# A change to a kernel

A Trainium2 kernel in raw Bass. Each change is traced through the code before it is run; then its result is given, and at the end why.

## The inputs

From the reference program:

~~~python
kernel_name = 'mk_audio_tower_d2_tok_audfeat1024_r4_413e8f'
~~~

The reference program's inputs, by name, type and shape:

~~~text
x: float32 [8, 128, 256]
L0_tok_W: float32 [256, 128]
L0_tok_b: float32 [256]
L0_attn_Wq: float32 [256, 256]
L0_attn_Wk: float32 [256, 256]
L0_attn_Wv: float32 [256, 256]
L0_attn_Wo: float32 [256, 256]
L0_attn_bo: float32 [256]
L0_ffn_gate_w: float32 [8, 256]
L0_ffn_gate_b: float32 [8]
L0_ffn_w1: float32 [8, 256, 1024]
L0_ffn_b1: float32 [8, 1024]
L0_ffn_w2: float32 [8, 1024, 256]
L0_ffn_b2: float32 [8, 256]
L1_attn_ln_gamma: float32 [256]
L1_attn_ln_beta: float32 [256]
L1_attn_Wq: float32 [256, 256]
L1_attn_bq: float32 [256]
L1_attn_Wk: float32 [256, 256]
L1_attn_bk: float32 [256]
L1_attn_Wv: float32 [256, 256]
L1_attn_bv: float32 [256]
L1_attn_Wo: float32 [256, 256]
L1_attn_bo: float32 [256]
L1_attn_mu: float32 [1, 1, 1, 1]
L1_ffn_weight: float32 [256, 256]
L1_ffn_bias: float32 [256]
~~~

## The kernel

This version passes the check below. Parts that the changes do not touch are left out, as marked.

~~~python
from contextlib import ExitStack
import concourse.bass as bass
from concourse import mybir
F32 = mybir.dt.float32
BF16 = mybir.dt.bfloat16
I32 = mybir.dt.int32
U32 = mybir.dt.uint32
U8 = mybir.dt.uint8
U16 = mybir.dt.uint16
ALU = mybir.AluOpType
ACT = mybir.ActivationFunctionType
AX = mybir.AxisListType.X
P = 128
B, C_IN, T = 8, 128, 256
D, HEADS = 256, 16
DH = D // HEADS
QT = T // P
TILES = B * QT
TOKENS = TILES * P
DC = D // P
EXPERTS, HID = 8, 1024
HC = HID // P
TOPK = 2
PAIRS = HEADS // 2
MOE_TILES = (TOKENS * TOPK + EXPERTS * (P - 1)) // P
# ... lines 26 to 30 left out
FP8_MAX = 448.0
# ... lines 32 to 39 left out
EARLY_TILES, EARLY_BATCHES = 8, 5
# ... lines 41 to 50 left out
def stages(batch, first, last):
    return not isinstance(batch, int) or first <= batch <= last
# ... lines 53 to 59 left out
def tower_kernel(nc, a, out):
    with ExitStack() as ctx:
        def sb(name, shape, dt):
            return ctx.enter_context(nc.sbuf_tensor(name, shape, dt))
        def sem(name):
            return ctx.enter_context(nc.semaphore(name))
        h = sb("h", [P, TILES, D], F32)
        ident = sb("ident", [P, P], F32)
        identb = sb("identb", [P, P], BF16)
# ... lines 69 to 72 left out
        w1T = sb("w1T", [P, 4, DC, D], F32)
        fqT = sb("fqT", [P, DC, D], BF16)
# ... lines 75 to 78 left out
        bo1 = sb("bo1", [P, D], F32)
# ... lines 80 to 84 left out
        before = sb("before", [P, P], BF16)
# ... lines 86 to 133 left out
        def carve(shape, dt, size):
            n = size
            for s in shape:
                n *= s
            start = used[0]
            used[0] = start + (n + 31) // 32 * 32
            assert used[0] <= ARENA, used[0]
            v = arena[:, start:start + n].bitcast(dt)
            if len(shape) == 2:
                v = v.rearrange("p (a b) -> p a b", a=shape[0])
            if len(shape) == 3:
                v = v.rearrange("p (a b c) -> p a b c", a=shape[0], b=shape[1])
            if len(shape) == 4:
                v = v.rearrange("p (a b c d) -> p a b c d", a=shape[0], b=shape[1], c=shape[2])
            return v
# ... lines 149 to 189 left out
        stackq1, stackk1 = [carve([HEADS, T], BF16, 2)], [carve([HEADS, T], BF16, 2)]
        n_xh = carve([QT, D], F32, 4)
        n_xT = carve([DC, T], F32, 4)
        n_qkp = [carve([3, DC, T], BF16, 2) for _ in range(2)]
        n_qkr = [carve([DC, T], F32, 4) for _ in range(2)]
        n_vaug = carve([2, QT, HEADS, 32], F32, 4)
        n_oa = carve([4, T], F32, 4)
        n_rr = carve([QT, HEADS], F32, 4)
        n_mom = carve([2, QT, 2], F32, 4)
# ... lines 199 to 205 stand in the diff
        slot_b = carve([TOPK * TILES, EXPERTS], F32, 4)
        slot_s = carve([4, TOPK * TILES], F32, 4)
        n_y = w0T[:, 0:TOPK]
        w8 = w0T[:, TOPK]
        w8e = w0T[:, TOPK + 1]
        n_onat = w0T[:, TOPK]
        n_oT = w0T[:, TOPK + 1]
        w8q = tok_wT[:].bitcast(BF16).rearrange("p (c d) -> p c d", c=DC)
        used[0] = 0
        first = carve([2, PAIRS, 2, 512], F32, 4)
# ... lines 216 to 218 left out
        x3 = carve([TILES, D], F32, 4)
        assert used[0] <= PREPARED
        used[0] = 0
        amax_x = carve([1], F32, 4)
        scale_x = carve([1], F32, 4)
        scale_i = carve([1], F32, 4)
        scale_o = carve([1], F32, 4)
        scale_up = carve([1], F32, 4)
# ... lines 227 to 230 left out
        f_qT = carve([2, DC, T], BF16, 2)
        f_o = carve([2, DC, T], BF16, 2)
        f_out = carve([2, QT, D], F32, 4)
        psum = ctx.enter_context(nc.psum_tensor("psum", [P, 8, 512], F32))
        area = [psum[:, 0:2, :], psum[:, 2:4, :]]
        pv_out = psum[:, 4:6, :].rearrange("p a (b t) -> p (a b) t", b=2)
        misc = [psum[:, 6, :], psum[:, 7, :]]
        turned = psum[:, 4:6, :]
        early_place = psum[:, 6, 0:EXPERTS]
        early_kept = psum[:, 6, EXPERTS:2 * EXPERTS]
        early_cand = psum[:, 6, P:P + EARLY_TILES]
        turned_max = psum[:, 4, :].bitcast(BF16)
        plan_place = psum[:, 6, 4 * EXPERTS:5 * EXPERTS]
        plan_tiles = psum[:, 6, 5 * EXPERTS:6 * EXPERTS]
        plan_cand = psum[:, 6, P:P + MOE_TILES - EARLY_TILES]
        xg = nc.dram_tensor("xg", (EXPERTS * CAP, D), F32, kind="Internal").ap()
        yg = nc.dram_tensor("yg", (SLOTS, D), F32, kind="Internal").ap()
        names = """w_tok w_heads w_in settle consts ones_done wT_mm wT_done
            xs_done scans_done ew_done tok_mm h0_done stat1 mv1 veps1 rstd1 xh_done xT_mm xT_done
# ... lines 250 to 266 left out
        S = {n: sem(n) for n in names}
        x_in = [sem(f"x_in{u}") for u in range(2)]
        LAST = B - 1
# ... lines 270 to 292 left out
        def load_tile(sp, i):
            r = sp.value_load(tile_row[0:1, i:i + 1], min_val=0, max_val=EXPERTS * CAP - P)
            sp.dma_start(xt_in[:, i % 2], xg[bass.ds(r, P), :]).then_inc(x_ld[i % 2], 16)
        def zero_tails(eng, experts):
            eng.wait_ge(S["set_done"], 1)
            eng.wait_ge(S["p_step"], COUNT_STEP)
            eng.wait_ge(S["zfill"], 16)
            for e in experts:
                n = eng.value_load(cnt[0:1, e:e + 1], min_val=0, max_val=TOKENS)
                eng.dma_start(xg[bass.ds(n + e * CAP, P), :], zeros[:]).then_inc(S["zfill"], 16)
        EARLY_VALID, EARLY_GRID, EARLY_READ, EARLY_E, EARLY_STEPS = 1, 5, 8, 9, 11
        COUNT_STEP, VALID_STEP, GRID_STEP, TILE_E_STEP = 12, 14, 17, 20
        LATE_LOADS = 17 * 16
        WT_STEPS = 10
        PLAN_STEPS = 22
        PLACE_STEPS = 22
# ... lines 309 to 315 stand in the diff
        GRID = 1.5 * UP * 2.0 ** -6
        W8_TILE = 8
        w8_am = psum[:, 5, 0:P]
        w8_turn = psum[:, 5, D:2 * D].bitcast(BF16)
        y_bank = psum[:, 4, 0:D]
        x_bank = psum[:, 7, 0:D]
        def quantised(dve, link, x, scale, y, e, t):
            link(dve.tensor_scalar(y, x, scale, FP8_MAX, ALU.mult, ALU.min))
            link(dve.tensor_single_scalar(e, y.bitcast(I32), EXPONENT, op=ALU.bitwise_and))
            link(dve.tensor_scalar(e.bitcast(F32), e.bitcast(F32), 2.0 ** -6, ROUNDER, ALU.max, ALU.mult))
# ... lines 326 to 331 left out
        def all_batches(iteration):
            for b in range(0, B + 2):
                iteration(b, b % 2, b // 2)
# ... lines 335 to 340 left out
        def products_made(eng, b, p):
            if p < 0:
                b, p = b - 1, p + PAIRS
            wait(eng, S["prodD"], PAIRS * b + p + 1)
        HALF = HC // 2
        with nc.Block() as block:
            @block.sync
            def _(sp):
# ... lines 349 to 351 left out
                def spread_row(dst, name, landed):
                    sp.dma_start(dst[:], row(a[name]).to_broadcast(list(dst.shape))).then_inc(landed, 16)
# ... lines 354 to 395 left out
                def iteration(b, u, k):
# ... lines 397 to 467 left out
                def iteration(b, u, k):
                    if stages(b + 1, 0, LAST):
                        spread(b + 1, 1 - u, 0, 0, S["n_qh"], S["n_stkq"])
                        spread(b + 1, 1 - u, 0, 1, S["n_kh"], S["n_stkk"])
                        spread(b + 1, 1 - u, 1, 0, S["n_qm"], S["n_stkq"])
                        spread(b + 1, 1 - u, 1, 1, S["n_km"], S["n_stkk"])
                        spread(b + 1, 1 - u, 2, 0, S["n_ql"], S["n_stkq"])
                        spread(b + 1, 1 - u, 2, 1, S["n_kl"], S["n_stkk"])
# ... lines 476 to 482 left out
            def _(pool):
# ... lines 484 to 510 left out
                def norm_scale(b, n, got, s_eps, s_rstd):
                    pool.wait_ge(got, QT * (b + 1))
                    settled(pool)
                    pool.tensor_scalar(veps[:, n, :], mv[:, n, :, 1], LN_EPS, None, ALU.add).then_inc(s_eps, 1)
                    pool.wait_ge(s_eps, b + 1)
                    pool.tensor_tensor(rstd[:, n, :], veps[:, n, :], half_exp[:], ALU.pow).then_inc(s_rstd, 1)
                def iteration(b, u, k):
                    if stages(b - 1, 0, LAST):
# ... lines 519 to 522 left out
                        pool.tensor_tensor(v, v, bo0[:].rearrange("p (o d) -> p o d", o=1).to_broadcast([P, QT, D]),
                                           ALU.add).then_inc(S["hbo_done"], 1)
# ... lines 525 to 537 left out
                def scale1(b, n, got, s_eps, s_rstd):
                    pool.wait_ge(got, QT * (b + 1))
                    settled(pool)
                    scale, shift = (1.0 + LN1_EPS, LN_EPS * LN1_EPS) if n == 0 else (1.0, LN_EPS)
                    pool.tensor_scalar(n_veps[:, n, :], n_mom[:, n, :, 1], scale, shift, ALU.mult, ALU.add).then_inc(s_eps, 1)
                    pool.wait_ge(s_eps, b + 1)
                    pool.tensor_tensor(n_rs[:, n, :], n_veps[:, n, :], half_exp[:], ALU.pow).then_inc(s_rstd, 1)
                def gather(b):
                    done = min(EARLY_TILES + 2 * EXPERTS, MOE_TILES) if b == 0 else min(2 * EXPERTS * (b + 1), MOE_TILES)
                    pool.wait_ge(S["place_step"], PLACE_STEPS)
                    for u in range(2):
                        pool.wait_ge(y_st[u], 16 * ((done + 1 - u) // 2))
                    wait(pool, S["comb_done"], 4 * b)
                    for c in range(TOPK):
                        for q in range(QT):
                            pool.indirect_dma_start(
                                out=n_y[:, c, q, :], out_offset=None, in_=yg[0:done * P, :],
                                in_offset=bass.IndirectOffsetOnAxis(ap=pos[:, c, b * QT + q:b * QT + q + 1], axis=0)
                            ).then_inc(y_in[b % 2], 16)
                def biased_h(b):
                    pool.wait_ge(S["n_xh"], QT * (b + 1))
# ... lines 559 to 581 stand in the diff
                gather(2)
                all_batches(iteration)
            @block.scalar
            def _(act):
                def weight_copy(n):
                    src = psum[:, n % 4, :].rearrange("p (k o) -> p k o", o=P)
                    w = (w0T, w1T)[n // 4][:, n % 4].rearrange("p c (j o) -> p (c j) o", o=P)
# ... lines 589 to 592 left out
                    act.activation(w, src, ACT.Copy, scale=DH ** -0.5 if n % 4 == 0 else 1.0).then_inc(S["wT_done"], 1)
                def late_copies():
# ... lines 595 to 597 left out
                    act.copy(gate_wT[:].rearrange("p c e -> p (c e)"), psum[:, 5, 0:DC * EXPERTS]).then_inc(S["wT_done"], 1)
                    act.copy(b1T[:].rearrange("p c e -> p (c e)"), psum[:, 5, P:P + HC * EXPERTS]).then_inc(S["wT_done"], 1)
                    act.wait_ge(S["w_in"], LATE_LOADS)
                    act.mul(cols[:, 2, :], cols[:, 2, :], DH ** -0.5).then_inc(S["wT_done"], 1)
# ... lines 602 to 607 left out
                def iteration(b, u, k):
# ... lines 609 to 611 left out
                    if stages(b + 1, 0, LAST):
                        act.wait_ge(S["xT_mm"], b + 2)
                        wait(act, S["v_mm"], b + 1)
                        act.copy(xT.rearrange("p c t -> p (c t)"), misc[1]).then_inc(S["xT_done"], 1)
                    if stages(b - 2, 0, LAST):
                        act.wait_ge(S["xt2_mm"], b - 1)
                        act.copy(x2T.rearrange("p c t -> p (c t)"), misc[0]).then_inc(S["xt2_done"], 1)
                    if stages(b + 1, 0, LAST):
                        act.wait_ge(S["k_mm"], b + 2)
                        wait(act, S["stk_k"], 16 * SLOTS6 * (b + 1))
                        act.copy(qkp[1][:, 0].rearrange("p c t -> p (c t)"), misc[1]).then_inc(S["kh_done"], 1)
                    if stages(b - 1, 0, LAST):
                        act.wait_ge(S["ot2_mm"], b)
                        wait(act, S["wo_mm"], b - 1)
                        act.copy(oT.rearrange("p c t -> p (c t)"), turned[:, 1, :]).then_inc(S["oT_done"], 1)
# ... lines 627 to 680 left out
                def second_part(b, which, got, done):
                    act.wait_ge(got, b + 1)
                    act.copy(n_qkp[which][:, 1], n_qkr[which]).then_inc(done, 1)
# ... lines 684 to 688 left out
                def tile(i, u):
# ... lines 690 to 702 left out
                    if has(i + 2):
                        act.wait_ge(S["tx_mm"], i + 3)
                        wait(act, S["l1_hi"], i + 1)
                        act.copy(xtT[:, u].rearrange("p c t -> p (c t)"), x_bank).then_inc(S["xtT_done"], 1)
# ... lines 707 to 712 left out
                    if i == W8_TILE + 4:
                        act.wait_ge(S["w8_mm"], 2)
                        act.copy(fqT[:].rearrange("p c t -> p (c t)"), w8_turn).then_inc(S["w8_done"], 1)
# ... lines 716 to 726 left out
                def copied_oa(b):
                    act.wait_ge(S["n_pv"], 4 * (b + 1))
                    wait(act, S["n_ot1"], b)
                    act.copy(n_oa, pv_out).then_inc(S["n_oa"], 1)
                def copied_oT(b):
                    act.wait_ge(S["n_ot2"], b + 1)
                    wait(act, S["n_wo"], b)
                    act.copy(n_oT.rearrange("p c t -> p (c t)"), misc[0]).then_inc(S["n_oT"], 1)
                def iteration(b, u, k):
                    v = 1 - u
                    def pass1(p):
                        if stages(b, 0, LAST):
                            act.wait_ge(S["s1_mm"], PAIRS * b + p + 1)
                            if b == 0 and p == 0:
                                act.wait_ge(S["y_ev"], MOE_TILES)
                            function(first[:, u, p], area[p % 2], FIRST[u]).then_inc(S["f1_done"], 1)
                    def pass2(p):
                        if stages(b, 0, LAST):
# ... lines 745 to 759 stand in the diff
                    pass1(4)
                    if stages(b + 1, 0, LAST):
# ... lines 762 to 768 stand in the diff
                    pass2(1)
                    pass2(2)
                    pass2(3)
                    pass2(4)
# ... lines 773 to 779 stand in the diff
                    x = x3[:, b * QT:(b + 1) * QT, :].rearrange("p q d -> p (q d)")
                    act.activation(f_up[:, b % 2], x, ACT.Copy, scale=scale_up).then_inc(S["f_y"], 1)
                def turned_out(b):
                    act.wait_ge(S["fT_mm"], b + 1)
                    if b >= 2:
                        act.wait_ge(S["f_mm"], b - 1)
                    act.copy(f_qT[:, b % 2].rearrange("p c t -> p (c t)"), psum[:, 2 + b % 2, 0:T].bitcast(BF16)
                             ).then_inc(S["fT_done"], 1)
                def rounded(b):
                    act.wait_ge(S["f_mm"], b + 1)
                    if b >= 2:
                        act.wait_ge(S["f_back"], b - 1)
                    for j in range(DC):
# ... lines 793 to 799 stand in the diff
                    turned_out(b)
                    if b + 2 < B:
                        scaled(b + 2)
                    if b == 0:
                        act.wait_ge(S["q_step"], BACK_STEP)
                    rounded(b)
            @block.vector
            def _(dve):
                dve.memset(decay, 1.0 - ALPHA).then_inc(S["ones_done"], 1)
                dve.memset(xslot[:], 0).then_inc(S["xslot_done"], 1)
                dve.memset(vaug[:, :, :, :, DH:32], 1.0).then_inc(S["ones_done"], 1)
                dve.wait_ge(S["ones_done"], 2)
                def candidates():
# ... lines 813 to 818 left out
                    dve.tensor_tensor(cand_min[:], cand_f[:, 0:1], cand_f[:, 1:2], ALU.subtract).then_inc(S["p_const"], 1)
                    dve.wait_ge(S["p_const"], 4)
                    dve.tensor_scalar(cand_min[:], cand_min[:], float(P // EXPERTS), None, ALU.mult).then_inc(S["p_const"], 1)
# ... lines 822 to 824 left out
                    dve.tensor_scalar(cand_full[:], cand_min[:], float(P - 1), None, ALU.add).then_inc(S["p_const"], 1)
                    dve.wait_ge(S["p_const"], 7)
                def split_rest(b, which, first, rest):
                    dve.wait_ge(first, b + 1)
                    dve.tensor_tensor(qkr[which], misc[which].rearrange("p (c t) -> p c t", c=DC), qkp[which][:, 0],
                                      ALU.subtract).then_inc(rest, 1)
                def split_last(b, which, second, last):
                    dve.wait_ge(second, b + 1)
                    dve.tensor_tensor(qkp[which][:, 2], qkr[which], qkp[which][:, 1], ALU.subtract).then_inc(last, 1)
                def statistics(b, n, s_stat, s_mv):
                    settled(dve)
                    for q in range(QT):
                        dve.bn_stats(bst[:, n, q, :], h[:, one(b * QT + q), :].rearrange("p o d -> p (o d)")).then_inc(s_stat, 1)
                    dve.wait_ge(s_stat, QT * (b + 1))
                    settled(dve)
                    for q in range(QT):
                        dve.bn_aggr(mv[:, n, q, :], bst[:, n, q, :]).then_inc(s_mv, 1)
                def normalise(b, n, dst, s_rstd, s_out):
                    dve.wait_ge(s_rstd, b + 1)
                    for q in range(QT):
                        dve.tensor_scalar(dst(q), h[:, one(b * QT + q), :], mv[:, n, q, 0:1], rstd[:, n, q:q + 1],
                                          ALU.subtract, ALU.mult).then_inc(s_out, 1)
# ... lines 847 to 947 left out
                def iteration(b, u, k):
                    o1 = turned.rearrange("p q (h c) -> p q h c", c=32)
# ... lines 950 to 1045 left out
                def drain_turned():
                    dve.wait_ge(S["ot1_mm"], B)
                    o1 = turned.rearrange("p q (h c) -> p q h c", c=32)
# ... lines 1049 to 1082 left out
                def split_last(b, which, second_part, last):
                    dve.wait_ge(second_part, b + 1)
                    dve.tensor_tensor(n_qkp[which][:, 2], n_qkr[which], n_qkp[which][:, 1], ALU.subtract).then_inc(last, 1)
# ... lines 1086 to 1088 left out
                def combine(b):
                    dve.wait_ge(y_in[b % 2], 64 * (b // 2 + 1))
                    for c in range(TOPK):
                        for q in range(QT):
                            n = b * QT + q
                            if c == 1:
                                dve.wait_ge(S["comb_done"], 4 * b + q + 1)
                            dve.scalar_tensor_tensor(out=h[:, n, :], in0=n_y[:, c, q, :], scalar=gates[:, n, c:c + 1],
                                                     in1=h[:, n, :], op0=ALU.mult, op1=ALU.add).then_inc(S["comb_done"], 1)
                    dve.wait_ge(S["comb_done"], 4 * (b + 1))
# ... lines 1099 to 1104 left out
                def stat1(b):
                    wait(dve, S["n_xh"], QT * b)
                    moments(b, 0, S["n_stat"], S["n_mv"])
# ... lines 1108 to 1157 left out
                def weight_maximum():
                    dve.wait_ge(S["w8_in"], 16)
                    chain(dve.tensor_reduce(w8s[:, 0:1], w8.rearrange("p c d -> p (c d)"), AX, ALU.max,
                                            apply_absolute_value=True))
# ... lines 1162 to 1172 left out
                def tile(i, u):
# ... lines 1174 to 1196 left out
                    if has(i):
# ... lines 1198 to 1200 left out
                        dve.tensor_tensor(yt[:, u], y_bank, b2r[:, one(e), :].rearrange("p o d -> p (o d)"),
                                          ALU.add).then_inc(S["y_ev"], 1)
# ... lines 1203 to 1206 left out
                        gate_logits(7, misc[0])
                    if i == 3:
                        rank_tokens(7, 1, dispatched(B // 2, 1, -3))
                        late_valid()
                    if i == 4:
# ... lines 1212 to 1218 stand in the diff
                    if i == 13:
                        slot_counts()
                    if i == 14:
                        tile_slots()
                    if i == 26:
                        combine(0)
                    if i == 27:
                        stat1(0)
# ... lines 1227 to 1250 left out
                def turned_sums(b):
                    dve.wait_ge(S["n_ot1"], b + 1)
                    wait(dve, S["n_on"], QT * b)
                    o1 = turned.rearrange("p q (h c) -> p q h c", c=32)
                    for q in range(QT):
                        dve.reciprocal(n_rr[:, q, :], o1[:, q, :, DH]).then_inc(S["n_rr"], 1)
                def divided(b):
                    o1 = turned.rearrange("p q (h c) -> p q h c", c=32)
                    for q in range(QT):
                        dve.wait_ge(S["n_rr"], QT * b + q + 1)
                        wait(dve, S["n_ot2"], b)
                        dve.tensor_tensor(n_onat[:, q].rearrange("p (j h d) -> p h j d", j=DC, d=DH),
                                          o1[:, q, :, 0:DH].rearrange("p (h j) d -> p h j d", j=DC),
                                          n_rr[:, q, :].rearrange("p (h j o) -> p h j o", j=DC, o=1).to_broadcast([P, HALVES, DC, DH]),
                                          ALU.mult).then_inc(S["n_on"], 1)
                def sum_h3(b):
                    dve.wait_ge(S["n_wo"], b + 1)
                    dve.wait_ge(S["n_hbo"], b + 1)
                    hv = h[:, bass.ds(b * QT, QT), :]
                    dve.tensor_tensor(hv, misc[0].rearrange("p (q d) -> p q d", q=QT), hv, ALU.add).then_inc(S["n_h3"], 1)
                def stat2(b):
                    dve.wait_ge(S["n_h3"], b + 1)
                    wait(dve, S["x3_done"], QT * b)
                    moments(b, 1, S["m_stat"], S["m_mv"])
                def norm2(b):
                    dve.wait_ge(S["m_rstd"], b + 1)
                    for q in range(QT):
                        dve.tensor_scalar(x3[:, one(b * QT + q), :], h[:, one(b * QT + q), :],
                                          n_mom[:, 1, q, 0:1], n_rs[:, 1, q:q + 1], ALU.subtract,
                                          ALU.mult).then_inc(S["x3_done"], 1)
                def maximum(b):
# ... lines 1282 to 1293 stand in the diff
                        divided(b - 1)
# ... lines 1295 to 1318 stand in the diff
                        if stages(b, 0, LAST):
# ... lines 1320 to 1345 stand in the diff
                assert q_steps[0] == BACK_STEP
                def quantise(b):
                    u = b % 2
                    dve.wait_ge(S["f_y"], b + 1)
# ... lines 1350 to 1352 left out
                    settle_scale(dve.tensor_scalar(f_e, f_e, GRID, None, ALU.max))
                    settle_scale(dve.scalar_tensor_tensor(out=f_t, in0=x3[:, b * QT:(b + 1) * QT, :].rearrange("p q d -> p (q d)"),
                                                          scalar=scale_x, in1=f_e, op0=ALU.mult, op1=ALU.add))
                    if b >= 2:
                        dve.wait_ge(S["fT_mm"], b - 1)
                    dve.tensor_tensor(f_q[:, u].rearrange("p q d -> p (q d)"), f_e, f_t, ALU.subtract).then_inc(S["qz_q"], 1)
# ... lines 1359 to 1374 left out
            def _(pe):
# ... lines 1376 to 1415 left out
                def scores_for_max(b, u, p):
# ... lines 1417 to 1423 left out
                    for i in range(2):
                        hd = 2 * p + i
                        dst = area[p % 2][:, i, :]
# ... lines 1427 to 1433 left out
                def shifted_scores(b, u, p):
# ... lines 1435 to 1438 left out
                    for i in range(2):
                        hd = 2 * p + i
                        dst = area[p % 2][:, i, :]
# ... lines 1442 to 1448 left out
                def weigh_values(b, u, g):
                    pe.wait_ge(S["exp_done"], PAIRS * b + 2 * g + 2)
                    if g == 0:
                        upto(pe, "v_done", b + 1)
                        wait(pe, S["on_done"], QT * b)
                    if g == 2:
                        wait(pe, S["oT_done"], b)
                    for kt in range(QT):
                        for i in range(4):
                            pr = probs[:, 2 * g + i // 2, i % 2]
                            dst = pv_out[32 * i:32 * i + 32, g]
                            mm = pe.matmul(dst if kt == 0 else dst[:, P:T], vaug[:, u, kt, head_of(4 * g + i), :],
                                           pr[:, 0:T] if kt == 0 else pr[:, T:T + P], start=(kt == 0), stop=(kt == 1))
                    mm.then_inc(S["pv_mm"], 1)
                def iteration(b, u, k):
# ... lines 1464 to 1469 left out
                    def values(g):
                        if stages(b, 0, LAST):
                            weigh_values(b, u, g)
                    def turned_input():
                        if stages(b + 1, 0, LAST):
                            pe.wait_ge(S["xh_done"], QT * (b + 2))
                            wait(pe, S["h1_done"], b - 1)
                            turn(misc[1], lambda q, c: xh[:, q, c * P:(c + 1) * P], S["xT_mm"])
# ... lines 1478 to 1637 left out
                def project_token_tile(bank, x, w, q):
                    for c in range(DC):
                        mm = pe.matmul(bank[:, q * D:(q + 1) * D], x[:, c, q * P:(q + 1) * P], w1T[:, w, c, :],
                                       start=(c == 0), stop=(c == DC - 1))
                    return mm
# ... lines 1643 to 1650 left out
                def weigh_values(b, u, g):
                    products_made(pe, b, 2 * g)
                    products_made(pe, b, 2 * g + 1)
                    if g == 0:
                        pe.wait_ge(S["n_v_done"], b + 1)
                        wait(pe, S["n_on"], QT * b)
                    for kt in range(QT):
                        for i in range(4):
                            mm = pe.matmul(pv_out[32 * i:32 * i + 32, g], n_vaug[:, u, kt, head_of(4 * g + i), :],
                                           first[:, u, 2 * g + i // 2, i % 2, kt * T:(kt + 1) * T],
                                           start=(kt == 0), stop=(kt == QT - 1))
                    mm.then_inc(S["n_pv"], 1)
                def idle_product():
                    pe.matmul(pv_out[:, 0:2, :], identb[:], fqT[:], start=True, stop=True)
                def turned_input(b):
                    pe.wait_ge(S["n_xh"], QT * (b + 1))
                    wait(pe, S["n_v_done"], b)
                    turn(side(b), lambda q, c: n_xh[:, q, c * P:(c + 1) * P], S["n_xT_mm"])
                def values(b):
                    pe.wait_ge(S["n_kr"], b + 1)
                    project_token_tile(side(b), n_xT, 2, 0)
                    project_token_tile(side(b), n_xT, 2, 1).then_inc(S["n_v_mm"], 1)
# ... lines 1673 to 1754 left out
                def turned_values(b):
                    pe.wait_ge(S["n_oa"], b + 1)
# ... lines 1757 to 1759 left out
                    mm.then_inc(S["n_ot1"], 1)
                def iteration(b, u, k):
                    v = 1 - u
                    def pass1(p):
                        if stages(b, 0, LAST):
                            if b == 0 and p == 0:
                                pe.wait_ge(S["set_done"], 3)
                            if p == 0:
                                pe.wait_ge(S["n_stkq"], 16 * SLOTS6 * (b + 1))
                                pe.wait_ge(S["n_stkk"], 16 * SLOTS6 * (b + 1))
                            if p < 2:
                                wait(pe, S["f2_done"], PAIRS * b - 1 + p)
                            else:
                                pe.wait_ge(S["f1_done"], PAIRS * b + p - 1)
                            scores(b, u, p, S["s1_mm"])
                    def pass2(p):
                        if stages(b, 0, LAST):
                            if p < 2:
                                pe.wait_ge(S["f1_done"], PAIRS * b + 7 + p)
                            else:
                                pe.wait_ge(S["f2_done"], PAIRS * b + p - 1)
                            scores(b, u, p, S["s2_mm"])
                    def idle_products(n):
                        if stages(b, 0, LAST):
# ... lines 1784 to 1799 stand in the diff
                        project_rows(misc[0], 0, S["n_q_mm"])
                    if stages(b - 1, 0, LAST):
                        turned_values(b - 1)
                    pass1(4)
                    if stages(b + 1, 0, LAST):
                        project_rows(misc[1], 1, S["n_k_mm"])
                    if stages(b - 1, 0, LAST):
                        pe.wait_ge(S["n_on"], QT * b)
# ... lines 1808 to 1824 stand in the diff
                    idle_products(2)
# ... lines 1826 to 1838 stand in the diff
                    u = b % 2
                    pe.wait_ge(S["qz_q"], b + 1)
                    if b >= 2:
                        pe.wait_ge(S["fT_done"], b - 1)
                    for c in range(DC):
                        for q in range(QT):
                            mm = pe.transpose(psum[:, 2 + u, 0:T].bitcast(BF16)[:, c * T + q * P:c * T + (q + 1) * P],
                                              f_q[:, u, q, c * P:(c + 1) * P], identb[:])
# ... lines 1847 to 1892 left out
~~~

## The check

Each version is built for the chip and then run in the instruction-level simulator with its race detector on. The run must end, and the outputs must be finite and agree with the reference within bounds. A version can fail by a data race, a semaphore race, a deadlock, NaN or inf, wrong values, a read of memory that it has not written, or a refusal by the build. The simulator fills memory that was never written with NaN and refuses most reads of bytes that still belong to an earlier tile.

## Change 1, to the kernel above

~~~diff
--- before.py
+++ after.py
@@ -199,7 +199,8 @@
         n_bst = carve([2, QT, 6], F32, 4)
         n_veps = carve([2, QT], F32, 4)
         n_rs = carve([2, QT], F32, 4)
-        amax = carve([2, QT], F32, 4)
+        amax = carve([QT], F32, 4)
+        edge = carve([3, QT], F32, 4)
         slot_i = carve([3, TOPK * TILES], I32, 4)
         slot_f = carve([3, TOPK * TILES], F32, 4)
         slot_t = carve([TOPK * TILES, EXPERTS], F32, 4)
@@ -309,7 +310,8 @@
         EXPONENT = 0x7F800000
         ROUNDER = 1.5 * 2.0 ** 20
         W8_STEPS = 11
-        SCALE_STEP = 6
+        UP_STEP = 4
+        SCALE_STEP = UP_STEP + 1
         BACK_STEP = SCALE_STEP + 2
         UP = 2.0 ** 20
         HALF_BIT = 1 << 22
@@ -559,23 +561,20 @@
                     v = h[:, bass.ds(b * QT, QT), :]
                     pool.tensor_tensor(v, v, bo1[:].rearrange("p (o d) -> p o d", o=1).to_broadcast([P, QT, D]),
                                        ALU.add).then_inc(S["n_hbo"], 1)
-                def second_part(b, which, got, done):
-                    pool.wait_ge(got, b + 1)
-                    pool.tensor_copy(n_qkp[which][:, 1], n_qkr[which]).then_inc(done, 1)
                 def iteration(b, u, k):
-                    if stages(b + 2, 3, LAST):
-                        gather(b + 2)
-                    if stages(b, 0, LAST):
-                        biased_h(b)
-                    if stages(b - 2, 0, LAST):
-                        scale1(b - 2, 1, S["m_mv"], S["m_eps"], S["m_rstd"])
-                    if stages(b + 2, 3, LAST):
+                    if stages(b - 1, 0, LAST):
+                        pool.wait_ge(S["n_xh"], QT * b)
+                        v = h[:, bass.ds((b - 1) * QT, QT), :]
+                        pool.tensor_tensor(v, v, bo1[:].rearrange("p (o d) -> p o d", o=1).to_broadcast([P, QT, D]),
+                                           ALU.add).then_inc(S["n_hbo"], 1)
+                    if stages(b + 3, 4, LAST):
+                        gather(b + 3)
+                    if stages(b + 2, 0, LAST):
                         scale1(b + 2, 0, S["n_mv"], S["n_eps"], S["n_rstd"])
-                    if stages(b + 1, 1, LAST):
-                        second_part(b + 1, 0, S["n_qr"], S["n_qm"])
-                        second_part(b + 1, 1, S["n_kr"], S["n_km"])
                     if b == 0:
-                        scale1(2, 0, S["n_mv"], S["n_eps"], S["n_rstd"])
+                        gather(3)
+                    if stages(b - 1, 0, LAST):
+                        scale1(b - 1, 1, S["m_mv"], S["m_eps"], S["m_rstd"])
                 for b in range(2):
                     gather(b)
                     scale1(b, 0, S["n_mv"], S["n_eps"], S["n_rstd"])
@@ -745,15 +744,15 @@
                             act.wait_ge(S["s2_mm"], PAIRS * b + p + 1)
                             products_made(act, b, p - 4)
                             function(second[:, p % 4], area[p % 2], FIRST[v]).then_inc(S["f2_done"], 1)
-                    pass1(0)
-                    pass1(1)
                     if stages(b + 1, 1, LAST):
                         turned_x(b + 1, 0)
+                    pass1(0)
                     if stages(b + 1, 1, LAST):
                         turned_x(b + 1, 1)
+                    pass1(1)
+                    if stages(b - 1, 0, LAST):
+                        copied_oa(b - 1)
                     pass1(2)
-                    if stages(b - 1, 0, LAST):
-                        copied_oa(b - 1)
                     pass1(3)
                     if stages(b + 1, 0, LAST):
                         high(b + 1, 0, S["n_q_mm"], S["n_stkq"], S["n_qh"])
@@ -762,7 +761,11 @@
                         high(b + 1, 1, S["n_k_mm"], S["n_stkk"], S["n_kh"])
                     if stages(b - 1, 0, LAST):
                         copied_oT(b - 1)
+                    if stages(b + 1, 0, LAST):
+                        second_part(b + 1, 0, S["n_qr"], S["n_qm"])
                     pass1(5)
+                    if stages(b + 1, 0, LAST):
+                        second_part(b + 1, 1, S["n_kr"], S["n_km"])
                     pass1(6)
                     pass1(7)
                     pass2(0)
@@ -773,7 +776,19 @@
                     pass2(5)
                     pass2(6)
                     pass2(7)
-                all_batches(iteration)
+                for b in range(B):
+                    iteration(b, b % 2, b // 2)
+                act.wait_ge(S["n_pv"], 4 * LAST + 2)
+                act.wait_ge(S["n_ot1"], LAST)
+                act.copy(n_oa[:, 0:2, :], pv_out[:, 0:2, :]).then_inc(S["n_oa"], 1)
+                for g in range(2, 4):
+                    act.wait_ge(S["n_pv"], 4 * LAST + g + 1)
+                    act.copy(n_oa[:, g, :], pv_out[:, g, :]).then_inc(S["n_oa"], 1)
+                act.wait_ge(S["n_wo"], LAST)
+                for q in range(QT):
+                    act.wait_ge(S["n_ot2"], B + q)
+                    act.copy(n_oT[:, :, q * P:(q + 1) * P],
+                             misc[0].rearrange("p (c t) -> p c t", c=DC)[:, :, q * P:(q + 1) * P]).then_inc(S["n_oT"], 1)
                 def scaled(b):
                     if b >= 2:
                         act.wait_ge(S["f_ed"], b - 1)
@@ -793,7 +808,7 @@
                         ins = act.activation(f_o[:, b % 2, j], psum[:, 4 + b % 2, j * T:(j + 1) * T], ACT.Identity,
                                              scale=scale_o, bias=ffn_b[:, j:j + 1])
                     ins.then_inc(S["f_o"], 1)
-                act.wait_ge(S["q_step"], SCALE_STEP)
+                act.wait_ge(S["q_step"], UP_STEP)
                 scaled(0)
                 scaled(1)
                 for b in range(B):
@@ -1212,7 +1227,7 @@
                         late_list()
                     if i == 11:
                         dve.memset(n_vaug[:, :, :, :, DH:32], 1.0).then_inc(S["set_done"], 1)
-                        dve.memset(amax[:, 1], 0.0).then_inc(S["set_done"], 1)
+                        dve.memset(edge[:, 2], 1e-12).then_inc(S["set_done"], 1)
                         split_slots()
                     if i == 12:
                         slot_levels()
@@ -1282,12 +1297,14 @@
                     dve.wait_ge(S["x3_done"], QT * (b + 1))
                     wait(dve, S["am_done"], 2 * b)
                     settled(dve)
-                    dve.tensor_reduce(amax[:, 0], x3[:, bass.ds(b * QT, QT), :], AX, ALU.max,
+                    dve.tensor_reduce(amax, x3[:, bass.ds(b * QT, QT), :], AX, ALU.max,
                                       apply_absolute_value=True).then_inc(S["am_done"], 1)
                     dve.wait_ge(S["am_done"], 2 * b + 1)
-                    dve.tensor_tensor(amax[:, 1], amax[:, 1], amax[:, 0], ALU.max).then_inc(S["am_done"], 1)
+                    dve.tensor_tensor(edge[:, 2], edge[:, 2], amax, ALU.max).then_inc(S["am_done"], 1)
                 def iteration(b, u, k):
                     v = 1 - u
+                    if stages(b + 2, 3, LAST):
+                        combine(b + 2)
                     if stages(b - 1, 0, LAST):
                         turned_sums(b - 1)
                     if stages(b - 1, 0, LAST):
@@ -1295,24 +1312,25 @@
                     if stages(b + 1, 0, LAST):
                         wait(dve, S["n_qm"], b + 1)
                         split_rest(b + 1, 0, S["n_qh"], S["n_qr"])
-                    if stages(b - 2, 0, LAST):
-                        maximum(b - 2)
-                    if stages(b + 1, 0, LAST):
-                        split_last(b + 1, 0, S["n_qm"], S["n_ql"])
                     if stages(b + 1, 0, LAST):
                         wait(dve, S["n_km"], b + 1)
                         split_rest(b + 1, 1, S["n_kh"], S["n_kr"])
+                    if b == 0:
+                        split_last(1, 0, S["n_qm"], S["n_ql"])
+                        split_last(1, 1, S["n_km"], S["n_kl"])
+                        combine(2)
+                    if stages(b + 2, 2, LAST):
+                        stat1(b + 2)
+                    if stages(b + 1, 2, LAST):
+                        split_last(b + 1, 0, S["n_qm"], S["n_ql"])
+                    if stages(b - 1, 0, LAST):
+                        sum_h3(b - 1)
                     if stages(b + 2, 3, LAST):
                         norm1(b + 2)
-                    if stages(b + 1, 0, LAST):
+                    if stages(b + 1, 2, LAST):
                         split_last(b + 1, 1, S["n_km"], S["n_kl"])
                     if stages(b - 1, 0, LAST):
-                        sum_h3(b - 1)
-                    if stages(b - 1, 0, LAST):
                         stat2(b - 1)
-                    if b == 0:
-                        combine(2)
-                        stat1(2)
                     if stages(b + 1, 1, LAST):
                         biased_v(b + 1, v)
                     for p in range(PAIRS):
@@ -1320,26 +1338,68 @@
                             multiply(b, u, p)
                         if b == 0 and p == 2:
                             norm1(2)
-                    if stages(b + 3, 3, LAST):
-                        combine(b + 3)
-                    if stages(b + 3, 3, LAST):
-                        stat1(b + 3)
-                    if stages(b - 1, 0, LAST):
+                    if stages(b - 1, 0, LAST - 2):
                         norm2(b - 1)
-                all_batches(iteration)
+                    if stages(b - 1, 0, LAST - 2):
+                        maximum(b - 1)
+                for b in range(B):
+                    iteration(b, b % 2, b // 2)
+                o1 = psum[:, 0:2, :].rearrange("p q (h c) -> p q h c", c=32)
+                def reciprocals(first_slot, end, count):
+                    dve.wait_ge(S["n_ot1"], count)
+                    dve.reciprocal(n_rr[:, :, first_slot:end], o1[:, :, first_slot:end, DH]).then_inc(S["n_rr"], 1)
+                def divided_slots(q, first_slot, end):
+                    heads = (end - first_slot) // DC
+                    return dve.tensor_tensor(
+                        n_onat[:, q].rearrange("p (j h d) -> p h j d", j=DC, d=DH)[:, first_slot // DC:end // DC],
+                        o1[:, q, first_slot:end, 0:DH].rearrange("p (h j) d -> p h j d", j=DC),
+                        n_rr[:, q, first_slot:end].rearrange("p (h j o) -> p h j o", j=DC, o=1).to_broadcast([P, heads, DC, DH]),
+                        ALU.mult)
+                EARLY_SLOTS = 12
+                dve.wait_ge(S["n_ot2"], LAST)
+                reciprocals(0, EARLY_SLOTS, B)
+                dve.wait_ge(S["n_rr"], QT * LAST + 1)
+                for q in range(QT):
+                    divided_slots(q, 0, EARLY_SLOTS)
+                norm2(LAST - 1)
+                reciprocals(EARLY_SLOTS, HEADS, B + 1)
+                dve.wait_ge(S["n_rr"], QT * LAST + 2)
+                for q in range(QT):
+                    divided_slots(q, EARLY_SLOTS, HEADS).then_inc(S["n_on"], 1)
+                maximum(LAST - 1)
+                dve.wait_ge(S["n_hbo"], B)
+                dve.wait_ge(S["x3_done"], QT * LAST)
+                for q in range(QT):
+                    n = LAST * QT + q
+                    dve.wait_ge(S["n_wo"], B + q)
+                    dve.tensor_tensor(h[:, n, :], misc[0][:, q * D:(q + 1) * D], h[:, n, :], ALU.add).then_inc(S["n_h3"], 1)
+                    dve.wait_ge(S["n_h3"], B + q)
+                    dve.bn_stats(n_bst[:, 1, q, :], h[:, n, :]).then_inc(S["m_stat"], 1)
+                    dve.wait_ge(S["m_stat"], QT * LAST + q + 1)
+                    dve.bn_aggr(n_mom[:, 1, q, :], n_bst[:, 1, q, :]).then_inc(S["m_mv"], 1)
+                last_rows = h[:, LAST * QT:B * QT, :]
+                dve.tensor_reduce(edge[:, 0], last_rows, AX, ALU.max).then_inc(S["am_done"], 1)
+                dve.tensor_reduce(edge[:, 1], last_rows, AX, ALU.min).then_inc(S["am_done"], 1)
+                dve.wait_ge(S["am_done"], 2 * B)
+                dve.wait_ge(S["m_rstd"], B)
+                for q in range(QT):
+                    dve.tensor_scalar(edge[:, 0:2, q], edge[:, 0:2, q], n_mom[:, 1, q, 0:1], n_rs[:, 1, q:q + 1],
+                                      ALU.subtract, ALU.mult).then_inc(S["am_done"], 1)
                 q_steps = [0]
                 def settle_scale(ins):
                     q_steps[0] += 1
                     ins.then_inc(S["q_step"], 1)
                     dve.wait_ge(S["q_step"], q_steps[0])
-                dve.wait_ge(S["am_done"], 2 * B)
-                settle_scale(dve.tensor_reduce(amax_x, amax[:, 1], AX, ALU.max))
+                dve.wait_ge(S["am_done"], 2 * B + 2)
+                settle_scale(dve.tensor_reduce(amax_x, edge.rearrange("p k q -> p (k q)"), AX, ALU.max,
+                                               apply_absolute_value=True))
+                norm2(LAST)
                 dve.wait_ge(S["am_mm"], 1)
                 settle_scale(dve.tensor_reduce(amax_x, psum[:, 0, 0:P], AX, ALU.max))
-                settle_scale(dve.tensor_scalar(amax_x, amax_x, 1e-12, None, ALU.max))
                 settle_scale(dve.reciprocal(scale_i, amax_x))
+                dve.wait_ge(S["x3_done"], QT * B)
+                settle_scale(dve.tensor_scalar(scale_up, scale_i, FP8_MAX * UP, FP8_MAX * UP, ALU.mult, ALU.min))
                 settle_scale(dve.tensor_scalar(scale_x, scale_i, FP8_MAX, FP8_MAX, ALU.mult, ALU.min))
-                settle_scale(dve.tensor_scalar(scale_up, scale_x, UP, None, ALU.mult))
                 assert q_steps[0] == SCALE_STEP
                 settle_scale(dve.reciprocal(scale_i, scale_x))
                 settle_scale(dve.scalar_tensor_tensor(out=scale_o, in0=scale_i, scalar=-1.0, in1=w8s[:, 3:4], op0=ALU.mult, op1=ALU.mult))
@@ -1784,16 +1844,16 @@
                             wait(pe, S["n_on"], QT * b)
                             for _ in range(n):
                                 idle_product()
+                    if stages(b + 1, 0, LAST):
+                        turned_input(b + 1)
                     pass1(0)
-                    if stages(b + 1, 0, LAST):
-                        turned_input(b + 1)
+                    if stages(b - 1, 0, LAST):
+                        weigh_values(b - 1, v, 2)
                     pass1(1)
-                    if stages(b - 1, 0, LAST):
-                        weigh_values(b - 1, v, 2)
                     pass1(2)
+                    if stages(b - 1, 0, LAST):
+                        weigh_values(b - 1, v, 3)
                     pass1(3)
-                    if stages(b - 1, 0, LAST):
-                        weigh_values(b - 1, v, 3)
                     if stages(b + 1, 0, LAST):
                         pe.wait_ge(S["n_xT_done"], DC * (b + 2))
                         wait(pe, S["n_h3"], b - 1)
@@ -1808,17 +1868,18 @@
                         upto(pe, "n_qr", b + 1)
                         turn(misc[0], lambda q, c: n_onat[:, q, c * P:(c + 1) * P], S["n_ot2"])
                     pass1(5)
-                    pass1(6)
                     if stages(b - 1, 0, LAST):
                         pe.wait_ge(S["n_oT"], b)
                         project_token_tile(misc[0], n_oT, 3, 0)
+                    pass1(6)
+                    if stages(b - 1, 0, LAST):
+                        project_token_tile(misc[0], n_oT, 3, 1).then_inc(S["n_wo"], 1)
                     pass1(7)
-                    if stages(b - 1, 0, LAST):
-                        project_token_tile(misc[0], n_oT, 3, 1).then_inc(S["n_wo"], 1)
+                    if stages(b + 1, 0, LAST):
+                        values(b + 1)
                     pass2(0)
-                    if stages(b + 1, 0, LAST):
-                        values(b + 1)
                     pass2(1)
+                    idle_products(2)
                     pass2(2)
                     idle_products(2)
                     pass2(3)
@@ -1826,13 +1887,50 @@
                     pass2(4)
                     idle_products(2)
                     pass2(5)
+                    idle_products(2)
+                    pass2(6)
                     if stages(b, 0, LAST):
                         weigh_values(b, u, 0)
-                    pass2(6)
                     pass2(7)
                     if stages(b, 0, LAST):
                         weigh_values(b, u, 1)
-                all_batches(iteration)
+                for b in range(B):
+                    iteration(b, b % 2, b // 2)
+                def kept_busy(n):
+                    for _ in range(n):
+                        pe.matmul(misc[1].rearrange("p (c t) -> p c t", c=DC), identb[:], fqT[:], start=True, stop=True)
+                def turned_group(g):
+                    for q in range(QT):
+                        mm = pe.transpose(psum[:, q, g * P:(g + 1) * P], n_oa[:, g, q * P:(q + 1) * P], ident[:])
+                    return mm
+                pe.wait_ge(S["n_v_done"], B)
+                kept_busy(2)
+                weigh_values(LAST, LAST % 2, 2)
+                pe.wait_ge(S["n_oa"], B)
+                pe.wait_ge(S["f2_done"], PAIRS * B - 1)
+                turned_group(0)
+                turned_group(1)
+                kept_busy(2)
+                pe.wait_ge(S["n_oa"], B + 1)
+                turned_group(2).then_inc(S["n_ot1"], 1)
+                weigh_values(LAST, LAST % 2, 3)
+                kept_busy(2)
+                pe.wait_ge(S["n_oa"], B + 2)
+                turned_group(3).then_inc(S["n_ot1"], 1)
+                kept_busy(2)
+                pe.wait_ge(S["n_h3"], LAST)
+                for q in range(QT):
+                    pe.wait_ge(S["n_on"], QT * LAST + q + 1)
+                    for c in range(DC):
+                        mm = pe.transpose(misc[0][:, c * T + q * P:c * T + (q + 1) * P], n_onat[:, q, c * P:(c + 1) * P], ident[:])
+                    mm.then_inc(S["n_ot2"], 1)
+                kept_busy(1)
+                for q in range(QT):
+                    pe.wait_ge(S["n_oT"], B + q)
+                    if q == 0:
+                        pe.wait_ge(S["n_oT"], B + 1)
+                    project_token_tile(misc[0], n_oT, 3, q).then_inc(S["n_wo"], 1)
+                kept_busy(8)
                 pe.wait_ge(S["q_step"], 1)
                 pe.transpose(psum[:, 0, 0:P], amax_x.to_broadcast([P, P]), ident[:]).then_inc(S["am_mm"], 1)
                 def turned_rows(b):
~~~

### Trace

1. The hunks, in order.
- Carve: `amax` shrinks to [2]; `edge` [3, 2] is new.
- Constants: `UP_STEP` 4, `SCALE_STEP` 5, `BACK_STEP` 7.
- Pool: `second_part` leaves; the bias add, `gather` and `scale1` shift batches (`n_hbo`, `comb_done`, `n_mv`, `m_mv`).
- Act loop: reordered; `second_part` is called here (`n_qm`, `n_km`).
- Act tail: the loop stops at b = 7; copies out of banks 4, 5 (`n_oa`) and bank 6 (`n_oT`).
- Act: `scaled` waits for `q_step` 4.
- DVE: `edge[:, 2]` is seeded with 1e-12 and carries the running maximum.
- DVE loop: `combine`, `stat1`, `norm2` and `maximum` move.
- DVE tail: reads banks 0, 1 and 6; `n_rr`, `n_on`, `n_h3`, `am_done`, `q_step`.
- PE loop: reordered, two more `idle_products`.
- PE tail: `kept_busy` into bank 7, `turned_group` into banks 0, 1, transposes and projection into bank 6.

2. Do the builder asserts hold? `settle_scale` runs two reduces, a reciprocal, `scale_up` (4) and `scale_x` (5), so `SCALE_STEP` = 5 is met. Two more give 7 = `BACK_STEP`. The arena grows by 32 bytes. `kept_busy` is a bf16 matmul of 512 fp32 columns, one bank, with `start=True`. The new PSUM readers are DVE and Act, each instruction with one PSUM input. All legal.

3. Is `edge` written before it is read? `edge[:, 2]` gets the memset at tile 11, one `set_done` increment as before. `edge[:, 0]` and `edge[:, 1]` are written by the two tail reduces. `am_done`: `maximum(0..5)` in trips 1 to 6 gives 12, `maximum(6)` gives 14, the reduces give 16 = `2 * B`, the two `tensor_scalar` give 18 = `2 * B + 2`. Each wait matches. The scaled row extremes are the extremes of `x3` for batch 7, since `rstd` is positive. `min(448/a, 448) * 2^20` equals the new `scale_up`.

4. Can Pool and DVE block each other?
- Trip 0: Pool `scale1(2, 0)` needs `n_mv` 6, which `stat1(2)` gives after `combine(2)`; `gather(2)` was issued before the loop. `gather(3)` needs `comb_done` 12, from the same `combine(2)`.
- Trip 1: DVE `combine(3)` needs `y_in[1]` 128, from `gather(1)` and `gather(3)`. Pool adds the bias to batch 0 (`n_hbo` 1), `gather(4)` waits for `comb_done` 16, `scale1(3, 0)` follows `stat1(3)`, and `norm1(3)` follows that. `scale1(0, 1)` follows `stat2(0)`.
- Trip 4 issues `gather(7)`; trip 5 combines it.
- Pool trip 8 gives `n_hbo` 8, then waits for `m_mv` 16: 14 from the loop, two from the tail `bn_aggr`.
No cycle appears. `n_rs[:, 1]` and `n_mom[:, 1]` are rewritten for batch 7 only after `dve.wait_ge(S["x3_done"], QT * LAST)`.

5. `second_part` on Act waits for `n_qr` b+2, which `split_rest` gives after `high`, earlier in Act's order. `split_last` waits for `n_qm`, then `sum_h3` for `n_wo`, which PE gives after `pass1(6)`; that needs Act's `pass1(4)`, already done. The chain closes. `side`, `upto`, `norm1` and `turned_x` are left out, so the bank of the earlier `turned_input` cannot be traced.

6. Counts at the end of the loop: `n_pv` 30; `n_oa`, `n_ot1`, `n_ot2`, `n_oT`, `n_wo`, `n_h3` 7 each; `n_rr` and `n_on` 14. The tails raise `n_oa` to 10, the five others to 9, `n_rr` and `n_on` to 16, `n_pv` to 32. The highest waits are `n_oa` 10, `n_ot1` 9, `n_ot2` 9, `n_oT` 9, `n_wo` 9, `n_h3` 9, `n_rr` 16, `n_on` 16 and `n_pv` 32. All are reachable.

7. Banks 4 and 5 in the tail. `pv_out` groups 0, 1 lie in bank 4, groups 2, 3 in bank 5. Act reads bank 4 at `n_pv` 30 while `weigh_values(7, 1, 2)` writes bank 5: different banks. Act reads group 2 at `n_pv` 31; `weigh_values(7, 1, 3)` stands behind `pe.wait_ge(S["n_oa"], B + 1)`, which that copy raises. Ordered.

8. Banks 0 and 1 against the scores. `area[0]` is last read by Act's `pass2(6)`, count 56 + 7 = 63; `pe.wait_ge(S["f2_done"], PAIRS * B - 1)` is 63. That covers the first `turned_group`.

9. Banks 0 and 1 against DVE. `turned_group(g)` writes `psum[:, q, g * P:(g + 1) * P]`, banks 0 and 1, all 128 partitions. `turned_group(2)` raises `n_ot1` to 8. DVE then runs `reciprocals(0, 12, 8)` and `divided_slots(q, 0, 12)`, reading columns 0 to 383 of both banks. Does anything keep `turned_group(3)`, columns 384 to 511 of the same banks, apart from those reads? PE's waits between the two groups are `products_made` (`prodD` 63 and 64) and `n_oa` 10. `prodD` comes from `multiply` in DVE's trip 7, before the tail. `n_oa` 10 comes from Act, which waits only for `n_pv` 32. The early `divided_slots` increment nothing, and PE never waits for `n_rr`. DVE waits for `n_ot1` 9 only after these reads. So PE's write and DVE's reads are unordered. The Trainium skill, page "PSUM — Partial Sum Buffer", states that two engines in one bank and quadrant collide even at disjoint columns, and that guards must go by bank. This is a bank conflict.

10. Bank 6, transposes. For q = 0 PE writes columns 0:128 and 256:384 and raises `n_ot2` to 8. Act copies those at `n_ot2` 8. PE's q = 1 transposes, columns 128:256 and 384:512, wait only for `n_on` 16 from DVE. Act's read and PE's write share bank 6 with no order between them: a second conflict.

11. Bank 6, projection. `pe.wait_ge(S["n_oT"], B + 1)` orders q = 0 behind both Act copies. `n_wo` 8 releases DVE's add on columns 0:256. PE's q = 1 projection into 256:512 waits for `n_oT` 9, already met, and goes on at once. The overlap with DVE's read is the third conflict.

12. Remaining places. `kept_busy` follows `n_v_done` 8, and `values(7)` had waited for `n_kr` 8, so bank 7's printed readers are done. The `am_mm` transpose into bank 0 follows `q_step` 1, after DVE's reads. `scaled` at `q_step` 4 follows `x3_done` 16. The added `idle_products` wait for `n_on` and precede `weigh_values(b, u, 0)`.

13. Weighing. The asserts, counts and values hold, and no deadlock shows in the printed lines. Three unordered same-bank pairs stand in the tail on every schedule. The first met is DVE reading banks 0 and 1 against `turned_group(3)`; the two in bank 6 come later. All three touch disjoint columns, so a detector that compares only bytes would let them through, which leaves some chance of a pass. The forecast is a data race by PSUM bank conflict.

Verdict before the run: it fails with a data race (chance of passing: 24 in 100).

### Result

The version failed with a data race.

~~~text
PsumBankConflict: PSUM bank conflict (core 0): PE WRITE(psum) and the earlier DVE READ(psum) both use PSUM bank 0, partitions 0-31, and nothing orders them: the earlier instruction is DVE instruction #1046 and engine PE is only synchronized with DVE instructions through #1044.
Prior Instruction I-6903 : DVE TensorTensor wait:S[n_rr]>=15 out=[dt.float32@w0T_set+1024:[[2048, 128], [16, 6], [128, 2], [1, 16]]] in=[dt.float32@psum_set:[[4096, 128], [32, 12], [1, 16]], dt.float32@arena_set+39424:[[41216, 128], [1, 12], [0, 16]]] op=AluOpType.mult 
Current Instruction I-13823 :  PE Matmult wait:S[n_oa]>=10 out=[dt.float32@psum_set+384:[[4096, 128], [1, 128]]] in=[dt.float32@ident_set:[[128, 128], [1, 128]], dt.float32@arena_set+39168:[[41216, 128], [1, 128]]] start_tensor_calc=True stop_tensor_calc=True is_transpose=True tile_size=(128, 128) tile_position=(0, 0) 
~~~

## Trying a fix

Step 9 found it: DVE #1046, `divided_slots(0, 0, 12)` at `n_rr` 15, against `turned_group(3)` at `n_oa` 10, with PE synchronized only through #1044. PE needs a count from both early products. Steps 10 and 11 name two bank 6 pairs, whose readers need the last PE count.

~~~diff
--- before.py
+++ after.py
@@ -787,5 +787,5 @@
                 act.wait_ge(S["n_wo"], LAST)
                 for q in range(QT):
-                    act.wait_ge(S["n_ot2"], B + q)
+                    act.wait_ge(S["n_ot2"], B + QT - 1)
                     act.copy(n_oT[:, :, q * P:(q + 1) * P],
                              misc[0].rearrange("p (c t) -> p c t", c=DC)[:, :, q * P:(q + 1) * P]).then_inc(S["n_oT"], 1)
@@ -1361,8 +1361,8 @@
                 dve.wait_ge(S["n_rr"], QT * LAST + 1)
                 for q in range(QT):
-                    divided_slots(q, 0, EARLY_SLOTS)
+                    divided_slots(q, 0, EARLY_SLOTS).then_inc(S["n_rr"], 1)
                 norm2(LAST - 1)
                 reciprocals(EARLY_SLOTS, HEADS, B + 1)
-                dve.wait_ge(S["n_rr"], QT * LAST + 2)
+                dve.wait_ge(S["n_rr"], QT * B + 2)
                 for q in range(QT):
                     divided_slots(q, EARLY_SLOTS, HEADS).then_inc(S["n_on"], 1)
@@ -1372,5 +1372,5 @@
                 for q in range(QT):
                     n = LAST * QT + q
-                    dve.wait_ge(S["n_wo"], B + q)
+                    dve.wait_ge(S["n_wo"], B + QT - 1)
                     dve.tensor_tensor(h[:, n, :], misc[0][:, q * D:(q + 1) * D], h[:, n, :], ALU.add).then_inc(S["n_h3"], 1)
                     dve.wait_ge(S["n_h3"], B + q)
@@ -1917,4 +1917,5 @@
                 kept_busy(2)
                 pe.wait_ge(S["n_oa"], B + 2)
+                pe.wait_ge(S["n_rr"], QT * B + 1)
                 turned_group(3).then_inc(S["n_ot1"], 1)
                 kept_busy(2)
~~~

The early products raise `n_rr` from 15 to 17, which releases `turned_group(3)`; the second reciprocal makes 18, and its wait follows. DVE needs only `n_ot1` 8 for the early part, so no cycle arises. Act and DVE enter bank 6 after PE's second increment, 9, in each phase. The remaining risk is a fault further along the tail or in left-out lines that the first conflict hid; a pass is likely. Chance of passing: 85 in 100.

The patched version passed the check.

The run confirms that the patched version passes the check; it was not run on a chip. The patch cures all three pairs with counted waits. It gives up the overlap of `turned_group(3)` with the early DVE reads, and of PE's q = 1 transposes and projection with the q = 0 readers. The split itself stays. No run tested the two bank 6 hunks alone, and the failing run stopped before them.

## Why change 1 failed

The rule comes from the message and from the Trainium skill, page "PSUM — Partial Sum Buffer": two engines in one bank and quadrant collide even at disjoint columns. On a chip, an overlap can raise a collision error and the read can return wrong data.

In the earlier kernel `turned_values(b)` raised `n_ot1` once, with its last instruction, before DVE read that batch's part of `turned`.

The trace in hindsight. Step 9 decided it: it named the banks, both sides of the pair and the wait that the message prints. The result settles the doubt of step 13: the detector compares banks, not only bytes. The bank 6 conflicts of steps 10 and 11 were not reached in the failing run; in the patched version both readers wait for PE's last count, so its pass fits those steps but does not test them alone. Step 5 rested on left-out lines (`side`, `upto`, `norm1`, `turned_x`), as did the origin of `prodD` in step 9 and the readers of bank 7 in step 12.

To carry over. When a change splits one PE write into parts so that a reader on another engine can start on the first part, list the PSUM bank and the 32-partition quadrants of every part. A later part needs another bank or other quadrants than the early read uses, or a wait on an increment that comes from the early read or is ordered after its end; otherwise the reader has to wait for the last part. Disjoint columns in the same bank and quadrant do not separate them.
